# A change to a kernel

A Trainium2 kernel in raw Bass. Each change is traced through the code before it is run; then its result is given, and at the end why.

## The inputs

From the reference program:

~~~python
kernel_name = 'mk_xattn_ffn_d1_seqx_r8_f7d8eb'
~~~

The reference program's inputs, by name, type and shape:

~~~text
x: float32 [32, 56, 128]
ctx_1024: float32 [32, 1500, 128]
mask_BxSxS2_bf1: bool [32, 56, 1500]
L0_xattn_Wk: float32 [128, 128]
L0_xattn_bk: float32 [128]
L0_xattn_Wq: float32 [128, 128]
L0_xattn_bq: float32 [128]
L0_xattn_Wv: float32 [128, 128]
L0_xattn_bv: float32 [128]
L0_xattn_Wo: float32 [128, 128]
L0_xattn_bo: float32 [128]
L0_ffn_gate_w: float32 [128, 8]
L0_ffn_gate_b: float32 [8]
L0_ffn_w1: float32 [8, 128, 512]
L0_ffn_b1: float32 [8, 512]
L0_ffn_w2: float32 [8, 512, 128]
L0_ffn_b2: float32 [8, 128]
~~~

## The kernel

This version passes the check below. Parts that the changes do not touch are left out, as marked.

~~~python
from contextlib import ExitStack
import numpy as np
import concourse.bass as bass
from concourse import mybir
B, S, S2, D = 32, 56, 1500, 128
H, HD = 16, 8
E, FF, TOP_K = 8, 512, 2
CAP = int(1.25 * B * S / E)
SLOT_TILE = 96
SLOT_TILES = 3
SLOTS = SLOT_TILE * SLOT_TILES
PAD = 64
PAIRS = B // 2
GP = 2
GROUPS = PAIRS // GP
GT = GP * 2 * PAD
KEYS = S + 1
HP = H // 2
VW = 2 * (HD + 1)
FC = FF // 128
REC = D + 2
N_DST = TOP_K * B * S
FAR = 8192.0
GONE = -1.0e30
PRODUCTS = 6
STACK_WRITES = 7
KQ = 4
KCH = 25
N_KCH = S2 // KQ // KCH
def wait(eng, sem, value):
    if isinstance(value, int) and value <= 0:
        return
    eng.wait_ge(sem, value)
def hold(eng, passed):
    eng.sem_inc(passed, 1)
def build(nc, x, ctx, mask, wk, bk, wq, bq, wv, bv, wo, bo, gate_w, gate_b, w1, b1, w2, b2, out):
    f32, bf16, i32, u8 = mybir.dt.float32, mybir.dt.bfloat16, mybir.dt.int32, mybir.dt.uint8
    ALU, ACT, X = mybir.AluOpType, mybir.ActivationFunctionType, mybir.AxisListType.X
    add, sub, mult = ALU.add, ALU.subtract, ALU.mult
    with ExitStack() as stack:
        def sb(name, shape, dt=f32):
            return stack.enter_context(nc.sbuf_tensor(name, shape, dt))
        def sem(name):
            return stack.enter_context(nc.semaphore(name))
        def dram(name, shape, dt=f32):
            return nc.dram_tensor(name, shape, dt, kind="Internal").ap()
# ... lines 47 to 54 left out
        before = sb("before", [128, 128], bf16)
        valid = sb("valid", [128, 128], bf16)
# ... lines 57 to 70 left out
        xs = sb("xs", [128, PAIRS, D])
        x2 = sb("x2", [128, PAIRS, D])
# ... lines 73 to 85 left out
        stat1, mv1 = sb("stat1", [128, GP, 6]), sb("mv1", [128, GP, 2])
        ve1, rs1, nb1 = (sb(n, [128, GP]) for n in ("ve1", "rs1", "nb1"))
        xn = sb("xn", [128, GP, D])
        frontT = sb("frontT", [128, 2, GT])
        qk = sb("qk", [128, 2, GT])
        rest = sb("rest", [128, 2, GT])
        parts = sb("parts", [128, 2, 3, GT], bf16)
# ... lines 93 to 102 left out
        stat2, mv2 = sb("stat2", [128, GP, 6]), sb("mv2", [128, GP, 2])
        ve2, rs2, nb2 = (sb(n, [128, GP]) for n in ("ve2", "rs2", "nb2"))
        xn2 = sb("xn2", [128, GP, D])
        rec = sb("rec", [128, TOP_K, GP, REC])
        xn2T = sb("xn2T", [128, GT])
        logit = sb("logit", [128, GP, E])
        lmax = sb("lmax", [128, GP])
        prob = sb("prob", [128, GP, E])
# ... lines 111 to 116 left out
        taken = sb("taken", [128, GP, E], bf16)
        earlier = sb("earlier", [128, GP, E], bf16)
# ... lines 119 to 134 left out
        bank = [stack.enter_context(nc.psum_tensor(f"bank{i}", [128, 512], f32)) for i in range(8)]
        score_b = [[bank[0], bank[1]], [bank[2], bank[0]]]
        probT_b = bank[4:6]
        post_b, front_b, mix_b = bank[3], bank[6], bank[7]
        av_p = mix_b[:, 0:HP * VW]
        post_p = post_b[:, 0:GT]
        gate_p = post_b[:, GT:GT + GP * E]
        rank_p = mix_b[:, HP * VW:HP * VW + GP * E]
# ... lines 143 to 146 left out
        passed = {n: sem(f"passed_{n}") for n in ("dve", "pool")}
        cleared, const_step, const_done, bias_step, bias_done = (
            sem(n) for n in ("cleared", "const_step", "const_done", "bias_step", "bias_done"))
# ... lines 150 to 152 left out
        stat1_d, mv1_d, ve1_d, rs1_d, nb1_d, xn_d = (
            sem(n) for n in ("stat1_d", "mv1_d", "ve1_d", "rs1_d", "nb1_d", "xn_d"))
        frontT_d, frontT_ev, qk_d, qk_ev = (sem(n) for n in ("frontT_d", "frontT_ev", "qk_d", "qk_ev"))
        hi_d, rest_d, mid_d, lo_d = (sem(n) for n in ("hi_d", "rest_d", "mid_d", "lo_d"))
        vT_d, vT_ev, v_d, vals_d = (sem(n) for n in ("vT_d", "vT_ev", "v_d", "vals_d"))
        score_d, max_d, sub_d, exp_d = (sem(n) for n in ("score_d", "max_d", "sub_d", "exp_d"))
        probT_d, probT_ev, av_d, rden_d, y_d = (sem(n) for n in ("probT_d", "probT_ev", "av_d", "rden_d", "y_d"))
        yT_d, yT_ev, o_d, xbo_d, x2_d = (sem(n) for n in ("yT_d", "yT_ev", "o_d", "xbo_d", "x2_d"))
        stat2_d, mv2_d, ve2_d, rs2_d, nb2_d, xn2_d = (
            sem(n) for n in ("stat2_d", "mv2_d", "ve2_d", "rs2_d", "nb2_d", "xn2_d"))
        xn2T_d, xn2T_ev, gate_d, lsub_d, lexp_d = (sem(n) for n in ("xn2T_d", "xn2T_ev", "gate_d", "lsub_d", "lexp_d"))
        route, weight_d, taken_d, earlier_d, rank_d, place, rec_free, rec_d, recw_d, slot_d, disp_out = (
            sem(n) for n in ("route", "weight_d", "taken_d", "earlier_d", "rank_d", "place", "rec_free", "rec_d", "recw_d", "slot_d",
                             "disp_out"))
# ... lines 167 to 175 left out
        def pipeline(eng, it):
            first, last = 2, GROUPS - 3
            for g in range(-3, first):
                it(g, g)
            with eng.Fori(first, last) as g:
                it(g, first)
            for g in range(last, GROUPS + 2):
                it(g, g)
        def stages(s):
            return (s + 3 < GROUPS, 0 <= s + 2 < GROUPS, 0 <= s + 1 < GROUPS, 0 <= s < GROUPS,
                    0 <= s - 1 < GROUPS, 0 <= s - 2)
# ... lines 187 to 213 left out
            def load_context(tile, signal, t):
                sp.dma_start(tile[:], ctx_tiles[:, bass.ds(GP * t, GP), :]).then_inc(signal, 16)
# ... lines 216 to 222 left out
            def load_rest():
                sp.dma_start(b1_s[:], b1).then_inc(wb_in, 16)
                sp.dma_start(b2_s[:], b2.rearrange("e d -> (e d)").partition_broadcast(128)
                             .rearrange("p (e d) -> p e d", e=E)).then_inc(wb_in, 16)
                for i in range(2):
                    sp.dma_start(w1_s[i][:], w1v[i]).then_inc(we_in[i], 16)
                    sp.dma_start(w2_s[i][:], w2v[i]).then_inc(we_in[i], 16)
                sp.dma_start(slots_d.rearrange("(p a) r -> p (a r)", p=128),
                             zeros[:, 0:E * SLOTS * REC // 128]).then_inc(zero_out, 16)
                sp.dma_start(choice_d.rearrange("(p a) r -> p (a r)", p=128), zeros).then_inc(zero_out, 16)
# ... lines 233 to 260 left out
            def load_expert(e, i, first):
                if not first:
                    sp.wait_ge(xgT_d, e - 1)
                    sp.wait_ge(wgt_d, e - 1)
                    sp.wait_ge(dst_d, e - 1)
                sp.dma_start(xg[i][:], slots_v[e]).then_inc(xg_in[i], 16)
                if not first:
                    sp.wait_ge(down_d, SLOT_TILES * (e - 1))
                    sp.dma_start(w1_s[i][:], w1v[e]).then_inc(we_in[i], 16)
                    sp.dma_start(w2_s[i][:], w2v[e]).then_inc(we_in[i], 16)
# ... lines 271 to 294 left out
        def _(pool):
# ... lines 296 to 317 left out
            with pool.If(flag > 0):
# ... lines 319 to 333 left out
                for w in range(KQ):
                    gp.tensor_tensor(mean[:], mean[:], quarter[:, w, :], add).then_inc(slow_step, 1)
                    pool.wait_ge(slow_step, N_KCH * KCH + 2 + w)
                gp.tensor_scalar(mean[:], mean[:], 1.0 / S2, None, mult).then_inc(slow_step, 1)
                pool.wait_ge(slow_step, N_KCH * KCH + 2 + KQ)
            pool.sem_inc(rec_free, 1)
            pool.dma_start(ctx_batches[:, S, :], mean[:]).then_inc(mean_out, 16)
            def it(g, s):
                norm, front, values, attn, router, dispatch = stages(s)
                if router:
                    pool.wait_ge(ve2_d, g)
                    gp.tensor_tensor(rs2[:], ve2[:], minus_half[:], ALU.pow).then_inc(rs2_d, 1)
                if front:
                    pool.wait_ge(hi_d, g + 3)
                    gp.tensor_tensor(rest[:], qk[:], parts[:, :, 0, :], sub).then_inc(rest_d, 1)
                if norm:
                    pool.wait_ge(ve1_d, g + 4)
                    gp.tensor_tensor(rs1[:], ve1[:], minus_half[:], ALU.pow).then_inc(rs1_d, 1)
                if front:
                    pool.wait_ge(mid_d, g + 3)
                    pool.wait_ge(rest_d, g + 3)
                    gp.tensor_tensor(parts[:, :, 2, :], rest[:], parts[:, :, 1, :], sub).then_inc(lo_d, 1)
                if dispatch:
                    pool.wait_ge(rec_d, 2 * (g - 1))
                    pool.wait_ge(recw_d, g - 1)
                    pool.wait_ge(slot_d, g - 1)
# ... lines 360 to 362 left out
                    for p in range(GP):
                        for k in range(TOP_K):
                            gp.indirect_dma_start(
                                out=slots_d, out_offset=bass.IndirectOffsetOnAxis(ap=slot_i[:, k, p:p + 1], axis=0),
                                in_=rec[:, k, p, :], in_offset=None, bounds_check=E * SLOTS - 1,
                                oob_is_err=False).then_inc(disp_out, 16)
                if front:
                    if s == -2:
                        pool.wait_ge(x_in, 32)
                        pool.wait_ge(bo_in, 16)
                    t = g + 2
                    gp.tensor_tensor(x2[:, bass.ds(GP * t, GP), :], xs[:, bass.ds(GP * t, GP), :],
                                     bo_s[:].unsqueeze(1).broadcast_to([128, GP, D]), add).then_inc(xbo_d, 1)
                if dispatch:
                    pool.wait_ge(disp_out, 64 * (g - 1))
                    pool.sem_inc(rec_free, 1)
            pipeline(pool, it)
            def send(e, i):
                if isinstance(e, int) and e == 0:
                    pool.wait_ge(zero_out, 16)
                pool.wait_ge(ow_d, e + 1)
                hold(pool, passed["pool"])
                for t in range(SLOT_TILES):
                    gp.indirect_dma_start(
                        out=choice_d, out_offset=bass.IndirectOffsetOnAxis(ap=dst_i[i][:, t:t + 1], axis=0),
                        in_=ow[i][:, t, :], in_offset=None, bounds_check=N_DST - 1,
                        oob_is_err=False).then_inc(comb_out[i], 16)
# ... lines 390 to 395 left out
        def _(act):
            sc = nc.scalar
            def it(g, s):
                norm, front, values, attn, router, dispatch = stages(s)
                def exponentials(p, i):
                    act.wait_ge(sub_d, 4 * g + 2 * p + i + 1)
                    heads = probs[p][:, 8 * i:8 * i + 8, 0:KEYS]
                    sc.activation(heads, heads, ACT.Exp).then_inc(exp_d, 1)
                def evacuate(p):
                    for i in range(2):
                        act.wait_ge(probT_d, 4 * g + 2 * p + i + 1)
                        sc.activation(probsT[p][:, 4 * i:4 * i + 4, :].rearrange("a h q -> a (h q)"), probT_b[i][:],
                                      ACT.Copy).then_inc(probT_ev, 1)
                def normalise(to, tiles, t, scale, shift, done):
                    for p in range(GP):
                        sc.activation(to[:, p, :], tiles[:, GP * t + p, :], ACT.Identity, bias=shift[:, p:p + 1],
                                      scale=scale[:, p:p + 1]).then_inc(done, 1)
                if router:
                    act.wait_ge(yT_d, g)
                    sc.activation(yT[:], post_p, ACT.Copy).then_inc(yT_ev, 1)
                if front:
                    act.wait_ge(frontT_d, g + 3)
                    sc.activation(frontT[:].rearrange("p a t -> p (a t)"), front_b[:], ACT.Copy).then_inc(frontT_ev, 1)
                if attn:
                    exponentials(0, 0)
                    exponentials(0, 1)
                if dispatch:
                    act.wait_ge(rec_free, g - 1)
                    act.wait_ge(xn2_d, GP * (g - 1))
                    sc.activation(rec[:, :, :, 0:D], xn2[:].unsqueeze(1).broadcast_to([128, TOP_K, GP, D]), ACT.Copy)\
                        .then_inc(rec_d, 1)
                    sc.activation(rec[:, :, :, D + 1], dest[:, :, bass.ds(GP * (g - 2), GP)], ACT.Copy)\
                        .then_inc(rec_d, 1)
                if attn:
                    evacuate(0)
                if front:
                    if s == -2:
                        act.wait_ge(bqs_done, 1)
                        act.wait_ge(w_in, 64)
                    act.wait_ge(qk_d, g + 3)
                    wait(act, lo_d, g + 2)
                    sc.activation(qk[:, 0, :], front_b[:, 0:GT], ACT.Identity, bias=bqs[:],
                                  scale=float(1.0 / np.sqrt(np.float32(HD)))).then_inc(qk_ev, 1)
                    sc.activation(qk[:, 1, :], front_b[:, GT:2 * GT], ACT.Identity, bias=bk_s[:])\
                        .then_inc(qk_ev, 1)
                    act.wait_ge(qk_ev, 2 * (g + 3))
                    wait(act, parts_out, 16 * STACK_WRITES * (g + 2))
                    sc.activation(parts[:, :, 0, :], qk[:], ACT.Copy).then_inc(hi_d, 1)
                if router:
                    act.wait_ge(nb2_d, g)
                    wait(act, xn2T_d, g - 1)
                    if dispatch:
                        act.wait_ge(rec_d, 2 * (g - 1) - 1)
                    normalise(xn2, x2, g - 1, rs2, nb2, xn2_d)
                if attn:
                    exponentials(1, 0)
                    exponentials(1, 1)
                if values:
                    act.wait_ge(vT_d, g + 2)
                    for n in range(2):
                        sc.activation(ctxvT[:, :, n, :], front_b[:, 0:GT].rearrange("p (b k) -> p b k", k=PAD),
                                      ACT.Copy).then_inc(vT_ev, 1)
                if router:
                    act.wait_ge(xn2T_d, g)
                    sc.activation(xn2T[:], post_p, ACT.Copy).then_inc(xn2T_ev, 1)
                if front:
                    act.wait_ge(rest_d, g + 3)
                    sc.activation(parts[:, :, 1, :], rest[:], ACT.Copy).then_inc(mid_d, 1)
                if attn:
                    evacuate(1)
                if router:
                    act.wait_ge(lsub_d, g)
                    sc.activation(prob[:], logit[:], ACT.Exp).then_inc(lexp_d, 1)
                if norm:
                    act.wait_ge(nb1_d, g + 4)
                    wait(act, frontT_d, g + 3)
                    normalise(xn, xs, g + 3, rs1, nb1, xn_d)
            pipeline(act, it)
            act.wait_ge(wb_in, 32)
            def expert(e, i):
                act.wait_ge(xgT_d, e + 1)
                sc.activation(xgT[i][:], probT_b[i][:, 0:SLOTS], ACT.Copy).then_inc(xgT_ev, 1)
                for f in (0, 2):
                    act.wait_ge(up_d, FC * e + f + 1)
                    sc.activation(hid[i][:, f, :], bank[f][:, 0:SLOTS], ACT.Relu, bias=b1_s[:, e, f:f + 1])\
                        .then_inc(hid_a, 1)
# ... lines 482 to 485 left out
        def _(dve):
# ... lines 487 to 524 left out
            def stats(t, tiles, stat, stat_d):
                for p in range(GP):
                    ve.bn_stats(stat[:, p, :], tiles[:, GP * t + p, :]).then_inc(stat_d, 1)
            def mean_variance(t, stat, mv, stat_d, mv_d):
                wait(dve, stat_d, GP * (t + 1))
                hold(dve, passed["dve"])
                for p in range(GP):
                    ve.bn_aggr(mv[:, p, :], stat[:, p, :]).then_inc(mv_d, 1)
            def add_eps(t, mv, vee, mv_d, ve_d):
                wait(dve, mv_d, GP * (t + 1))
                ve.tensor_scalar(vee[:], mv[:, :, 1], 1e-5, None, add).then_inc(ve_d, 1)
            def shift(t, mv, rs, nb, rs_d, nb_d):
                wait(dve, rs_d, t + 1)
                ve.scalar_tensor_tensor(nb[:], mv[:, :, 0], -1.0, rs[:], mult, mult).then_inc(nb_d, 1)
            def clear_buffers():
                dve.wait_ge(w_in, 64)
                ve.tensor_scalar(bqs[:], bq_s[:], float(1.0 / np.sqrt(np.float32(HD))), None, mult)\
                    .then_inc(bqs_done, 1)
                ve.memset(chosen[:], 0.0).then_inc(all_clear, 1)
                for p in range(GP):
                    ve.memset(probs[p][:], 0.0)
                ve.memset(earlier[:], 0.0).then_inc(cleared, 1)
                ve.memset(vals[:], 0.0).then_inc(cleared, 1)
                dve.wait_ge(cleared, 5)
                ve.memset(vals[0:PAD, :, :, HD], 1.0)
                ve.memset(vals[PAD:128, :, :, VW - 1], 1.0).then_inc(cleared, 1)
            def it(g, s):
                norm, front, values, attn, router, dispatch = stages(s)
                def maxima(p, i):
                    dve.wait_ge(score_d, 4 * g + 2 * p + i + 1)
                    ve.reduce_max(row_max[:, p, 8 * i:8 * i + 8],
                                  score_b[p][i][:].rearrange("q (h k) -> q h k", k=PAD)[:, :, 0:KEYS], X)\
                        .then_inc(max_d, 1)
                def less_maxima(p, i):
                    if i == 0:
                        wait(dve, probT_d, 4 * (g - 1) + 2 * p + 2)
                    dve.wait_ge(max_d, 4 * g + 2 * p + i + 1)
                    ve.tensor_tensor(probs[p][:, 8 * i:8 * i + 8, 0:KEYS],
                                     score_b[p][i][:].rearrange("q (h k) -> q h k", k=PAD)[:, :, 0:KEYS],
                                     row_max[:, p, 8 * i:8 * i + 8].unsqueeze(2).broadcast_to([128, 8, KEYS]), sub)\
                        .then_inc(sub_d, 1)
                def divide(p, t):
                    dve.wait_ge(av_d, 2 * t + p + 1)
                    heads = av_p.rearrange("q (h d) -> q h d", d=HD + 1)
                    ve.reciprocal(rden[:, p, :], heads[:, :, HD]).then_inc(rden_d, 1)
                    dve.wait_ge(rden_d, 2 * t + p + 1)
                    ve.tensor_tensor(y[:, p, :].rearrange("q (h d) -> q h d", d=HD), heads[:, :, 0:HD],
                                     rden[:, p, :].unsqueeze(2).broadcast_to([128, H, HD]), mult).then_inc(y_d, 1)
                def values_in(j):
                    if s == 0 and j == 0:
                        dve.wait_ge(wl_in, 80)
                    dve.wait_ge(v_d, g + 1)
                    wait(dve, av_d, 2 * g)
                    half = slice(PAD * j, PAD * (j + 1))
                    ve.tensor_tensor(
                        vals[half, :, :, (HD + 1) * j:(HD + 1) * j + HD],
                        front_b[half, :].rearrange("k (b h two d) -> k b h two d", b=2 * GP, two=2, d=HD)[:, :, :, j, :],
                        bv_s[half, :].rearrange("k (h two d) -> k h two d", two=2, d=HD)[:, :, j, :]
                        .unsqueeze(1).broadcast_to([PAD, 2 * GP, HP, HD]), add).then_inc(vals_d, 1)
                def per_tile(ap):
                    return ap.unsqueeze(2).broadcast_to([128, GP, E])
                def ranks():
                    t = g - 2
                    dve.wait_ge(rank_d, t + 1)
                    rank = rank_p.rearrange("q (p e) -> q p e", e=E)
                    ve.tensor_scalar(over[:], rank, CAP + 0.5, FAR, ALU.is_gt, mult).then_inc(place, 1)
                    ve.tensor_tensor(slot_e[:], rank, slot_base[:].unsqueeze(1).broadcast_to([128, GP, E]), add)\
                        .then_inc(place, 1)
                    ve.tensor_tensor(earlier[:, 0, :], earlier[:, 1, :], taken[:, 1, :], add).then_inc(earlier_d, 1)
                def slots_of_experts():
                    dve.wait_ge(place, 4 * (g - 2) + 2)
                    ve.tensor_tensor(slot_e[:], slot_e[:], over[:], add).then_inc(place, 1)
                def slots_of_choices():
                    dve.wait_ge(place, 4 * (g - 2) + 3)
                    ve.tensor_tensor(slot_k[:], onehot[:], slot_e[:].unsqueeze(1)
                                     .broadcast_to([128, TOP_K, GP, E]), mult).then_inc(place, 1)
                def slots():
                    dve.wait_ge(place, 4 * (g - 1))
                    dve.wait_ge(rec_free, g - 1)
                    dve.wait_ge(weight_d, g - 1)
                    ve.tensor_copy(rec[:, :, :, D], weight[:]).then_inc(recw_d, 1)
                    with nc.allow_low_precision(reason="slots are whole numbers, summed in float32"):
                        ve.reduce_sum(slot_i[:], slot_k[:], X).then_inc(slot_d, 1)
                def residual():
                    dve.wait_ge(o_d, g)
                    dve.wait_ge(xbo_d, g)
                    tiles = x2[:, bass.ds(GP * (g - 1), GP), :].rearrange("q p d -> q (p d)")
                    ve.tensor_tensor(tiles, tiles, post_p, add).then_inc(x2_d, 1)
                if router:
                    divide(1, g - 1)
                if s == -2:
                    clear_buffers()
                if attn:
                    values_in(0)
                    values_in(1)
                    maxima(0, 0)
                    less_maxima(0, 0)
                    maxima(0, 1)
                    less_maxima(0, 1)
                if router:
                    residual()
                if attn:
                    maxima(1, 0)
                if router:
                    dve.wait_ge(x2_d, g)
                    hold(dve, passed["dve"])
                    stats(g - 1, x2, stat2, stat2_d)
                if dispatch:
                    ranks()
                if router:
                    mean_variance(g - 1, stat2, mv2, stat2_d, mv2_d)
                if dispatch:
                    slots_of_experts()
                if router:
                    add_eps(g - 1, mv2, ve2, mv2_d, ve2_d)
                if attn:
                    less_maxima(1, 0)
                if dispatch:
                    slots_of_choices()
# ... lines 644 to 649 left out
                if attn:
                    less_maxima(1, 1)
                if norm:
                    stats(g + 3, xs, stat1, stat1_d)
                    mean_variance(g + 3, stat1, mv1, stat1_d, mv1_d)
                if attn:
                    divide(0, g)
                if norm:
                    add_eps(g + 3, mv1, ve1, mv1_d, ve1_d)
                    if not attn:
                        shift(g + 3, mv1, rs1, nb1, rs1_d, nb1_d)
                if router:
                    t = g - 1
                    steps = [0]
                    def step(ins):
                        steps[0] += 1
                        ins.then_inc(route, 1)
                    def after():
                        dve.wait_ge(route, ROUTE * t + steps[0])
                    dve.wait_ge(gate_d, g)
                    step(ve.tensor_tensor(logit[:], gate_p.rearrange("q (p e) -> q p e", e=E),
                                          gb_s[:].unsqueeze(1).broadcast_to([128, GP, E]), add))
                    after()
                    step(ve.reduce_max(lmax[:], logit[:], X))
                    after()
                    ve.tensor_tensor(logit[:], logit[:], per_tile(lmax[:]), sub).then_inc(lsub_d, 1)
                if norm and attn:
                    shift(g + 3, mv1, rs1, nb1, rs1_d, nb1_d)
                if router:
                    dve.wait_ge(lexp_d, g)
                    step(ve.reduce_sum(esum[:], prob[:], X))
                    after()
                    step(ve.reciprocal(esum[:], esum[:]))
                    after()
                    step(ve.tensor_tensor(prob[:], prob[:], per_tile(esum[:]), mult))
                    after()
                    hold(dve, passed["dve"])
                    for p in range(GP):
                        step(ve.max(top[:, p, :], prob[:, p, :]))
                    after()
                    hold(dve, passed["dve"])
                    for p in range(GP):
                        step(ve.max_index(top_i[:, p, :], top[:, p, :], prob[:, p, :]))
                    step(ve.tensor_tensor(topsum[:], top[:, :, 0], top[:, :, 1], add))
                    after()
                    step(ve.tensor_tensor(onehot[:], expert_no[:].unsqueeze(1).unsqueeze(1)
                                          .broadcast_to([128, TOP_K, GP, E]),
                                          top_i[:, :, 0:TOP_K].rearrange("q p k -> q k p").unsqueeze(3)
                                          .broadcast_to([128, TOP_K, GP, E]), ALU.is_equal))
                    step(ve.reciprocal(topsum[:], topsum[:]))
                    after()
                    ve.tensor_tensor(taken[:], onehot[:, 0], onehot[:, 1], add).then_inc(taken_d, 1)
                    ve.tensor_tensor(weight[:], top[:, :, 0:TOP_K].rearrange("q p k -> q k p"),
                                     topsum[:].unsqueeze(1).broadcast_to([128, TOP_K, GP]), mult).then_inc(weight_d, 1)
                    dve.wait_ge(taken_d, g)
                    wait(dve, earlier_d, 2 * t)
                    ve.tensor_tensor(earlier[:, 1, :], earlier[:, 0, :], taken[:, 0, :], add).then_inc(earlier_d, 1)
                    assert steps[0] == ROUTE, steps
            ROUTE = 12
            pipeline(dve, it)
            def weights_and_places(e, i, first=False):
                dve.wait_ge(xg_in[i], 8 * (e - i) + 16)
                if not first:
                    dve.wait_ge(comb_out[i], 8 * SLOT_TILES * (e - i))
                ve.tensor_copy(weight_s[i][:], xg[i][:, :, D]).then_inc(wgt_d, 1)
                ve.tensor_scalar(far_s[i][:], xg[i][:, :, D + 1], 0.5, FAR, ALU.is_lt, mult).then_inc(far_d, 1)
                dve.wait_ge(far_d, e + 1)
                ve.scalar_tensor_tensor(dst_i[i][:], xg[i][:, :, D + 1], -1.0, far_s[i][:], add, add).then_inc(dst_d, 1)
            def expert(e, i, more=True, first=False):
                for f in (1, 3):
                    dve.wait_ge(up_d, FC * e + f + 1)
# ... lines 721 to 750 left out
        def _(pe):
# ... lines 752 to 755 left out
            def it(g, s):
                norm, front, values, attn, router, dispatch = stages(s)
                def scores(p, i):
                    wait(pe, sub_d, 4 * g + ((0, -2), (-1, 1))[p][i])
                    rows = bias[:, GP * g + p, :].unsqueeze(1).broadcast_to([128, 8, PAD])
                    mm(score_b[p][i][:], ident_b[:], rows, start=True, stop=False, skip_group_check=True)
                    for h in range(8):
                        for j in range(2):
                            cols = slice(128 * p + PAD * j, 128 * p + PAD * (j + 1))
                            last = mm(score_b[p][i][PAD * j:PAD * (j + 1), PAD * h:PAD * (h + 1)],
                                      q6[:, 8 * i + h, cols], k6[:, 8 * i + h, cols], start=False, stop=True,
                                      skip_group_check=True)
                    last.then_inc(score_d, 1)
                def transpose_probs(p):
                    for i in range(2):
                        pe.wait_ge(exp_d, 4 * g + 2 * p + i + 1)
                        wait(pe, probT_ev, 4 * g + 2 * p + i - 1)
                        for h in range(4):
                            hp = 4 * i + h
                            last = tr(probT_b[i][:, 128 * h:128 * (h + 1)],
                                      probs[p][:, 2 * hp:2 * hp + 2, :].rearrange("q h k -> q (h k)"), ident[:])
                        last.then_inc(probT_d, 1)
                def mix_values(p):
                    pe.wait_ge(probT_ev, 4 * g + 2 * p + 2)
                    pe.wait_ge(vals_d, 2 * (g + 1))
                    wait(pe, y_d, 2 * g + p)
                    if dispatch:
                        pe.wait_ge(place, 4 * (g - 2) + 2)
                    for j in range(2):
                        for hp in range(HP):
                            last = mm(av_p[PAD * j:PAD * (j + 1), VW * hp:VW * (hp + 1)],
                                      probsT[p][:, hp, PAD * j:PAD * (j + 1)], vals[:, GP * p + j, hp, :],
                                      start=True, stop=True, skip_group_check=True)
                    last.then_inc(av_d, 1)
                if s == -2:
                    pe.wait_ge(w_in, 64)
                def transpose_to_post(tile):
                    for p in range(GP):
                        last = tr(post_p[:, 128 * p:128 * (p + 1)], tile[:, p, :], ident[:])
                    return last
                if attn:
                    if s == 0:
                        pe.wait_ge(bias_done, 1)
                        pe.wait_ge(cleared, 6)
                    pe.wait_ge(stacks_in, 32 * (g + 1))
                    scores(0, 0)
                if router:
                    pe.wait_ge(y_d, 2 * g)
                    transpose_to_post(y).then_inc(yT_d, 1)
                if attn:
                    scores(0, 1)
                if dispatch:
                    pe.wait_ge(earlier_d, 2 * (g - 2) + 1)
                    pe.wait_ge(y_d, 2 * g if attn else 2 * GROUPS)
                    mm(rank_p, before[:], taken[:].rearrange("q p e -> q (p e)"), start=True, stop=False)
                    mm(rank_p, valid[:], earlier[:].rearrange("q p e -> q (p e)"), start=False, stop=True)\
                        .then_inc(rank_d, 1)
                if front:
                    pe.wait_ge(xn_d, GP * (g + 3))
                    pe.wait_ge(ctxk_in, 16 * (g + 3))
                    wait(pe, vals_d, 2 * (g + 1))
                    for p in range(GP):
                        tr(front_b[:, 128 * p:128 * (p + 1)], xn[:, p, :], ident[:])
                        last = tr(front_b[:, GT + 128 * p:GT + 128 * (p + 1)], ctxk[:, p, :], ident[:])
                    last.then_inc(frontT_d, 1)
                if attn:
                    scores(1, 0)
# ... lines 823 to 829 left out
                    last.then_inc(o_d, 1)
                if attn:
                    scores(1, 1)
                if attn:
                    transpose_probs(0)
                if front:
                    pe.wait_ge(frontT_ev, g + 3)
                    mm(front_b[:, 0:GT], wq_s[:], frontT[:, 0, :], start=True, stop=True)
                    mm(front_b[:, GT:2 * GT], wk_s[:], frontT[:, 1, :], start=True, stop=True).then_inc(qk_d, 1)
                if attn:
                    mix_values(0)
                if router:
                    pe.wait_ge(xn2_d, GP * g)
                    transpose_to_post(xn2).then_inc(xn2T_d, 1)
                if attn:
                    transpose_probs(1)
                if values:
                    if front:
                        pe.wait_ge(qk_ev, 2 * (g + 3))
                    else:
                        wait(pe, vals_d, 2 * (g + 1))
                    pe.wait_ge(ctxv_in, 16 * (g + 2))
                    for p in range(GP):
                        last = tr(front_b[:, 128 * p:128 * (p + 1)], ctxv[:, p, :], ident[:])
                    last.then_inc(vT_d, 1)
                if router:
                    pe.wait_ge(xn2T_ev, g)
                    for p in range(GP):
                        last = mm(gate_p[:, E * p:E * (p + 1)], xn2T[:, 128 * p:128 * (p + 1)], gw_s[:],
                                  start=True, stop=True)
                    last.then_inc(gate_d, 1)
                if values:
                    if s == -1:
                        pe.wait_ge(wl_in, 80)
                    pe.wait_ge(vT_ev, 2 * (g + 2))
                    for b in range(2 * GP):
                        last = mm(front_b[:, D * b:D * (b + 1)], ctxvT[:, b, :, :].rearrange("c n k -> c (n k)"),
                                  wv_s[:], start=True, stop=True)
                    last.then_inc(v_d, 1)
                if attn:
                    mix_values(1)
            pipeline(pe, it)
            def transpose_slots(e, i):
                pe.wait_ge(xg_in[i], 8 * (e - i) + 16)
                wait(pe, xgT_ev, e - 1)
                for t in range(SLOT_TILES):
                    last = tr(probT_b[i][:, SLOT_TILE * t:SLOT_TILE * (t + 1)], xg[i][:, t, 0:D],
                              ident[0:SLOT_TILE, 0:SLOT_TILE])
                last.then_inc(xgT_d, 1)
            def expert(e, i, more):
                pe.wait_ge(we_in[i], 16 * (e - i) + 32)
                pe.wait_ge(xgT_ev, e + 1)
                wait(pe, hid_a, 2 * e)
                wait(pe, hid_v, 2 * e)
                for f in range(FC):
# ... lines 885 to 905 left out
def kernel(x, ctx_1024, mask_BxSxS2_bf1, L0_xattn_Wk, L0_xattn_bk, L0_xattn_Wq, L0_xattn_bq, L0_xattn_Wv,
# ... lines 907 to 910 left out
    def by_feature(a):
        a = np.asarray(a)
        return np.ascontiguousarray(a.reshape(*a.shape[:-1], H, HD).swapaxes(-1, -2).reshape(a.shape))
# ... lines 914 to 925 left out
    ins, feed = [], {}
    for name, a in arrays.items():
        a = np.ascontiguousarray(a)
        feed[f"{name}_in"] = a
        ins.append(nc.dram_tensor(f"{name}_in", a.shape, mybir.dt.from_np(a.dtype), kind="ExternalInput").ap())
    out = nc.dram_tensor("out", (B, S, D), mybir.dt.float32, kind="ExternalOutput").ap()
# ... lines 932 to 934 left out
~~~

## The check

Each version is built for the chip and then run in the instruction-level simulator with its race detector on. The run must end, and the outputs must be finite and agree with the reference within bounds. A version can fail by a data race, a semaphore race, a deadlock, NaN or inf, wrong values, a read of memory that it has not written, or a refusal by the build. The simulator fills memory that was never written with NaN and refuses most reads of bytes that still belong to an earlier tile. The race detector takes semaphore waits and drains, with what follows from them, as order. Queue order serves between TensorE's matmuls and transposes, except in the row-tile case below; on another engine it does not order a compute instruction's write after an earlier compute instruction's read, whatever the distance. It also counts as data races, when nothing orders them, two engines on one PSUM bank and 32-partition quadrant, reads included; two matmuls from different row tiles of one tiling mode into one bank and quadrant; and two Pool instructions in which different Q7 cores both read or both write the same 16 partitions, the cores being counted from each operand's start partition. A wait on an engine's compute instruction covers its earlier compute instructions. Most reads of SBUF or PSUM bytes last written under another tensor's name are refused, padding included.

## Change 1, to the kernel above

~~~diff
--- before.py
+++ after.py
@@ -343,16 +343,9 @@
                 if router:
                     pool.wait_ge(ve2_d, g)
                     gp.tensor_tensor(rs2[:], ve2[:], minus_half[:], ALU.pow).then_inc(rs2_d, 1)
-                if front:
-                    pool.wait_ge(hi_d, g + 3)
-                    gp.tensor_tensor(rest[:], qk[:], parts[:, :, 0, :], sub).then_inc(rest_d, 1)
                 if norm:
                     pool.wait_ge(ve1_d, g + 4)
                     gp.tensor_tensor(rs1[:], ve1[:], minus_half[:], ALU.pow).then_inc(rs1_d, 1)
-                if front:
-                    pool.wait_ge(mid_d, g + 3)
-                    pool.wait_ge(rest_d, g + 3)
-                    gp.tensor_tensor(parts[:, :, 2, :], rest[:], parts[:, :, 1, :], sub).then_inc(lo_d, 1)
                 if dispatch:
                     pool.wait_ge(rec_d, 2 * (g - 1))
                     pool.wait_ge(recw_d, g - 1)
@@ -366,6 +359,13 @@
                                 out=slots_d, out_offset=bass.IndirectOffsetOnAxis(ap=slot_i[:, k, p:p + 1], axis=0),
                                 in_=rec[:, k, p, :], in_offset=None, bounds_check=E * SLOTS - 1,
                                 oob_is_err=False).then_inc(disp_out, 16)
+                if front:
+                    pool.wait_ge(hi_d, g + 3)
+                    gp.tensor_tensor(rest[:], qk[:], parts[:, :, 0, :], sub).then_inc(rest_d, 1)
+                if front:
+                    pool.wait_ge(mid_d, g + 3)
+                    pool.wait_ge(rest_d, g + 3)
+                    gp.tensor_tensor(parts[:, :, 2, :], rest[:], parts[:, :, 1, :], sub).then_inc(lo_d, 1)
                 if front:
                     if s == -2:
                         pool.wait_ge(x_in, 32)
@@ -413,12 +413,6 @@
                 if router:
                     act.wait_ge(yT_d, g)
                     sc.activation(yT[:], post_p, ACT.Copy).then_inc(yT_ev, 1)
-                if front:
-                    act.wait_ge(frontT_d, g + 3)
-                    sc.activation(frontT[:].rearrange("p a t -> p (a t)"), front_b[:], ACT.Copy).then_inc(frontT_ev, 1)
-                if attn:
-                    exponentials(0, 0)
-                    exponentials(0, 1)
                 if dispatch:
                     act.wait_ge(rec_free, g - 1)
                     act.wait_ge(xn2_d, GP * (g - 1))
@@ -426,8 +420,23 @@
                         .then_inc(rec_d, 1)
                     sc.activation(rec[:, :, :, D + 1], dest[:, :, bass.ds(GP * (g - 2), GP)], ACT.Copy)\
                         .then_inc(rec_d, 1)
+                if front:
+                    act.wait_ge(frontT_d, g + 3)
+                    sc.activation(frontT[:].rearrange("p a t -> p (a t)"), front_b[:], ACT.Copy).then_inc(frontT_ev, 1)
+                if attn:
+                    exponentials(0, 0)
+                    exponentials(0, 1)
                 if attn:
                     evacuate(0)
+                if attn:
+                    exponentials(1, 0)
+                    exponentials(1, 1)
+                if router:
+                    act.wait_ge(nb2_d, g)
+                    wait(act, xn2T_d, g - 1)
+                    if dispatch:
+                        act.wait_ge(rec_d, 2 * (g - 1) - 1)
+                    normalise(xn2, x2, g - 1, rs2, nb2, xn2_d)
                 if front:
                     if s == -2:
                         act.wait_ge(bqs_done, 1)
@@ -442,30 +451,21 @@
                     wait(act, parts_out, 16 * STACK_WRITES * (g + 2))
                     sc.activation(parts[:, :, 0, :], qk[:], ACT.Copy).then_inc(hi_d, 1)
                 if router:
-                    act.wait_ge(nb2_d, g)
-                    wait(act, xn2T_d, g - 1)
-                    if dispatch:
-                        act.wait_ge(rec_d, 2 * (g - 1) - 1)
-                    normalise(xn2, x2, g - 1, rs2, nb2, xn2_d)
-                if attn:
-                    exponentials(1, 0)
-                    exponentials(1, 1)
+                    act.wait_ge(xn2T_d, g)
+                    sc.activation(xn2T[:], post_p, ACT.Copy).then_inc(xn2T_ev, 1)
+                if attn:
+                    evacuate(1)
                 if values:
                     act.wait_ge(vT_d, g + 2)
                     for n in range(2):
                         sc.activation(ctxvT[:, :, n, :], front_b[:, 0:GT].rearrange("p (b k) -> p b k", k=PAD),
                                       ACT.Copy).then_inc(vT_ev, 1)
                 if router:
-                    act.wait_ge(xn2T_d, g)
-                    sc.activation(xn2T[:], post_p, ACT.Copy).then_inc(xn2T_ev, 1)
+                    act.wait_ge(lsub_d, g)
+                    sc.activation(prob[:], logit[:], ACT.Exp).then_inc(lexp_d, 1)
                 if front:
                     act.wait_ge(rest_d, g + 3)
                     sc.activation(parts[:, :, 1, :], rest[:], ACT.Copy).then_inc(mid_d, 1)
-                if attn:
-                    evacuate(1)
-                if router:
-                    act.wait_ge(lsub_d, g)
-                    sc.activation(prob[:], logit[:], ACT.Exp).then_inc(lexp_d, 1)
                 if norm:
                     act.wait_ge(nb1_d, g + 4)
                     wait(act, frontT_d, g + 3)
@@ -571,10 +571,11 @@
                     ve.tensor_tensor(y[:, p, :].rearrange("q (h d) -> q h d", d=HD), heads[:, :, 0:HD],
                                      rden[:, p, :].unsqueeze(2).broadcast_to([128, H, HD]), mult).then_inc(y_d, 1)
                 def values_in(j):
-                    if s == 0 and j == 0:
+                    if s == -1 and j == 0:
                         dve.wait_ge(wl_in, 80)
-                    dve.wait_ge(v_d, g + 1)
-                    wait(dve, av_d, 2 * g)
+                        dve.wait_ge(cleared, 6)
+                    dve.wait_ge(v_d, g + 2)
+                    wait(dve, av_d, 2 * (g + 1))
                     half = slice(PAD * j, PAD * (j + 1))
                     ve.tensor_tensor(
                         vals[half, :, :, (HD + 1) * j:(HD + 1) * j + HD],
@@ -610,101 +611,115 @@
                     dve.wait_ge(xbo_d, g)
                     tiles = x2[:, bass.ds(GP * (g - 1), GP), :].rearrange("q p d -> q (p d)")
                     ve.tensor_tensor(tiles, tiles, post_p, add).then_inc(x2_d, 1)
-                if router:
-                    divide(1, g - 1)
-                if s == -2:
-                    clear_buffers()
-                if attn:
-                    values_in(0)
-                    values_in(1)
-                    maxima(0, 0)
-                    less_maxima(0, 0)
-                    maxima(0, 1)
-                    less_maxima(0, 1)
-                if router:
-                    residual()
-                if attn:
-                    maxima(1, 0)
-                if router:
-                    dve.wait_ge(x2_d, g)
-                    hold(dve, passed["dve"])
-                    stats(g - 1, x2, stat2, stat2_d)
-                if dispatch:
-                    ranks()
-                if router:
-                    mean_variance(g - 1, stat2, mv2, stat2_d, mv2_d)
-                if dispatch:
-                    slots_of_experts()
-                if router:
-                    add_eps(g - 1, mv2, ve2, mv2_d, ve2_d)
-                if attn:
-                    less_maxima(1, 0)
-                if dispatch:
-                    slots_of_choices()
-                if attn:
-                    maxima(1, 1)
-                if dispatch:
-                    slots()
-                if router:
-                    shift(g - 1, mv2, rs2, nb2, rs2_d, nb2_d)
-                if attn:
-                    less_maxima(1, 1)
-                if norm:
-                    stats(g + 3, xs, stat1, stat1_d)
-                    mean_variance(g + 3, stat1, mv1, stat1_d, mv1_d)
-                if attn:
-                    divide(0, g)
-                if norm:
-                    add_eps(g + 3, mv1, ve1, mv1_d, ve1_d)
-                    if not attn:
-                        shift(g + 3, mv1, rs1, nb1, rs1_d, nb1_d)
-                if router:
-                    t = g - 1
-                    steps = [0]
-                    def step(ins):
-                        steps[0] += 1
-                        ins.then_inc(route, 1)
-                    def after():
-                        dve.wait_ge(route, ROUTE * t + steps[0])
-                    dve.wait_ge(gate_d, g)
+                def step(ins):
+                    ins.then_inc(route, 1)
+                def after(t, steps):
+                    dve.wait_ge(route, ROUTE * t + steps)
+                def logits(t):
+                    dve.wait_ge(gate_d, t + 1)
                     step(ve.tensor_tensor(logit[:], gate_p.rearrange("q (p e) -> q p e", e=E),
                                           gb_s[:].unsqueeze(1).broadcast_to([128, GP, E]), add))
-                    after()
+                    after(t, 1)
                     step(ve.reduce_max(lmax[:], logit[:], X))
-                    after()
+                    after(t, 2)
                     ve.tensor_tensor(logit[:], logit[:], per_tile(lmax[:]), sub).then_inc(lsub_d, 1)
-                if norm and attn:
-                    shift(g + 3, mv1, rs1, nb1, rs1_d, nb1_d)
-                if router:
-                    dve.wait_ge(lexp_d, g)
+                def experts_probs(t):
+                    dve.wait_ge(lexp_d, t + 1)
                     step(ve.reduce_sum(esum[:], prob[:], X))
-                    after()
+                    after(t, 3)
                     step(ve.reciprocal(esum[:], esum[:]))
-                    after()
+                    after(t, 4)
                     step(ve.tensor_tensor(prob[:], prob[:], per_tile(esum[:]), mult))
-                    after()
+                    after(t, 5)
                     hold(dve, passed["dve"])
                     for p in range(GP):
                         step(ve.max(top[:, p, :], prob[:, p, :]))
-                    after()
+                def two_greatest(t):
+                    after(t, 5 + GP)
                     hold(dve, passed["dve"])
                     for p in range(GP):
                         step(ve.max_index(top_i[:, p, :], top[:, p, :], prob[:, p, :]))
                     step(ve.tensor_tensor(topsum[:], top[:, :, 0], top[:, :, 1], add))
-                    after()
+                def choices(t):
+                    after(t, 6 + 2 * GP)
                     step(ve.tensor_tensor(onehot[:], expert_no[:].unsqueeze(1).unsqueeze(1)
                                           .broadcast_to([128, TOP_K, GP, E]),
                                           top_i[:, :, 0:TOP_K].rearrange("q p k -> q k p").unsqueeze(3)
                                           .broadcast_to([128, TOP_K, GP, E]), ALU.is_equal))
                     step(ve.reciprocal(topsum[:], topsum[:]))
-                    after()
+                def weights(t):
+                    after(t, 8 + 2 * GP)
                     ve.tensor_tensor(taken[:], onehot[:, 0], onehot[:, 1], add).then_inc(taken_d, 1)
                     ve.tensor_tensor(weight[:], top[:, :, 0:TOP_K].rearrange("q p k -> q k p"),
                                      topsum[:].unsqueeze(1).broadcast_to([128, TOP_K, GP]), mult).then_inc(weight_d, 1)
-                    dve.wait_ge(taken_d, g)
+                def add_earlier(t):
+                    dve.wait_ge(taken_d, t + 1)
                     wait(dve, earlier_d, 2 * t)
                     ve.tensor_tensor(earlier[:, 1, :], earlier[:, 0, :], taken[:, 0, :], add).then_inc(earlier_d, 1)
-                    assert steps[0] == ROUTE, steps
+                if s == -2:
+                    clear_buffers()
+                if attn:
+                    maxima(0, 0)
+                if dispatch:
+                    two_greatest(g - 2)
+                if attn:
+                    less_maxima(0, 0)
+                if dispatch:
+                    choices(g - 2)
+                if attn:
+                    maxima(0, 1)
+                if dispatch:
+                    weights(g - 2)
+                if attn:
+                    less_maxima(0, 1)
+                if dispatch:
+                    add_earlier(g - 2)
+                if router:
+                    residual()
+                if attn:
+                    maxima(1, 0)
+                if router:
+                    dve.wait_ge(x2_d, g)
+                    hold(dve, passed["dve"])
+                    stats(g - 1, x2, stat2, stat2_d)
+                if norm:
+                    stats(g + 3, xs, stat1, stat1_d)
+                if dispatch:
+                    ranks()
+                if router:
+                    mean_variance(g - 1, stat2, mv2, stat2_d, mv2_d)
+                if norm:
+                    mean_variance(g + 3, stat1, mv1, stat1_d, mv1_d)
+                if dispatch:
+                    slots_of_experts()
+                if router:
+                    add_eps(g - 1, mv2, ve2, mv2_d, ve2_d)
+                if norm:
+                    add_eps(g + 3, mv1, ve1, mv1_d, ve1_d)
+                if attn:
+                    less_maxima(1, 0)
+                if dispatch:
+                    slots_of_choices()
+                if attn:
+                    maxima(1, 1)
+                if dispatch:
+                    slots()
+                if router:
+                    shift(g - 1, mv2, rs2, nb2, rs2_d, nb2_d)
+                if attn:
+                    less_maxima(1, 1)
+                if norm:
+                    shift(g + 3, mv1, rs1, nb1, rs1_d, nb1_d)
+                if attn:
+                    divide(0, g)
+                if router:
+                    logits(g - 1)
+                    experts_probs(g - 1)
+                if attn:
+                    divide(1, g)
+                if values:
+                    values_in(0)
+                    values_in(1)
             ROUTE = 12
             pipeline(dve, it)
             def weights_and_places(e, i, first=False):
@@ -804,12 +819,6 @@
                     transpose_to_post(y).then_inc(yT_d, 1)
                 if attn:
                     scores(0, 1)
-                if dispatch:
-                    pe.wait_ge(earlier_d, 2 * (g - 2) + 1)
-                    pe.wait_ge(y_d, 2 * g if attn else 2 * GROUPS)
-                    mm(rank_p, before[:], taken[:].rearrange("q p e -> q (p e)"), start=True, stop=False)
-                    mm(rank_p, valid[:], earlier[:].rearrange("q p e -> q (p e)"), start=False, stop=True)\
-                        .then_inc(rank_d, 1)
                 if front:
                     pe.wait_ge(xn_d, GP * (g + 3))
                     pe.wait_ge(ctxk_in, 16 * (g + 3))
@@ -830,6 +839,12 @@
                     last.then_inc(o_d, 1)
                 if attn:
                     scores(1, 1)
+                if dispatch:
+                    pe.wait_ge(earlier_d, 2 * (g - 2) + 1)
+                    pe.wait_ge(y_d, 2 * g if attn else 2 * GROUPS)
+                    mm(rank_p, before[:], taken[:].rearrange("q p e -> q (p e)"), start=True, stop=False)
+                    mm(rank_p, valid[:], earlier[:].rearrange("q p e -> q (p e)"), start=False, stop=True)\
+                        .then_inc(rank_d, 1)
                 if attn:
                     transpose_probs(0)
                 if front:
@@ -858,6 +873,8 @@
                         last = mm(gate_p[:, E * p:E * (p + 1)], xn2T[:, 128 * p:128 * (p + 1)], gw_s[:],
                                   start=True, stop=True)
                     last.then_inc(gate_d, 1)
+                if attn:
+                    mix_values(1)
                 if values:
                     if s == -1:
                         pe.wait_ge(wl_in, 80)
@@ -866,8 +883,6 @@
                         last = mm(front_b[:, D * b:D * (b + 1)], ctxvT[:, b, :, :].rearrange("c n k -> c (n k)"),
                                   wv_s[:], start=True, stop=True)
                     last.then_inc(v_d, 1)
-                if attn:
-                    mix_values(1)
             pipeline(pe, it)
             def transpose_slots(e, i):
                 pe.wait_ge(xg_in[i], 8 * (e - i) + 16)
~~~

### Trace

1. The hunks, in the diff's order.
- Pool: the `rest` and `lo` instructions (`rest`, `parts`, waits `hi_d`, `mid_d`, `rest_d`) move below `rs1` and below the dispatch DMAs.
- ACT: `rec` goes before `frontT`; `exponentials(1,*)` and `normalise(xn2...)` go before `qk`; `xn2T`, `evacuate(1)`, `ctxvT`, `prob` and mid are reordered.
- DVE `values_in`: now for group g+1, with `v_d` g+2, `av_d` 2(g+1) and an extra `cleared` 6.
- DVE `it`: the router is cut into functions, and `two_greatest` to `add_earlier` run one iteration later with t = g-2. `divide(1, g)` and `values_in` end the iteration. The `xs` stats interleave with the `x2` stats, and `shift(g+3)` has one place.
- PE: the `rank_p` matmuls (bank 7) go after `scores(1,1)`; `mix_values(1)` goes before the v matmuls into `front_b` (bank 6).

2. Sizes: PAIRS = 16, GROUPS = 8. `it` runs s = -3..1 unrolled, then a loop g = 2..4 with s = 2, then s = 5..9. norm holds for s ≤ 4, front for -2..5, values for -1..6, attn for 0..7, router for 1..8, dispatch for 2..9.

3. Route counts. logits makes 2, experts_probs 3 + GP = 5 (total 7), two_greatest 2 + 1 (10), choices 2 (12). The waits `5 + GP` = 7, `6 + 2 * GP` = 10 and `8 + 2 * GP` = 12 agree, and ROUTE stays 12. For t = 0, steps 1..7 run at g = 1 and 8..12 at g = 2, before `logits(1)`. The count is sound.

4. Do the values carried across iterations survive? `prob` is rewritten by ACT after `act.wait_ge(lsub_d, g)`, a DVE instruction later than `two_greatest(g-2)`. `top` is rewritten in `experts_probs(g-1)`, after route waits that cover `weights(g-2)`. `onehot` is read by `slot_k`, closed by `dve.wait_ge(place, 4 * (g - 1))`. `weight` is read by the `recw_d` copy; the later `after(t, 1)` covers it before the next write. `taken` is read by PE (closed by `rank_d`) and by the `earlier[:, 0]` add (closed by the later place waits).

5. `earlier_d`: add_earlier gives 2t+1 and ranks 2t+2. At g = 2 the wait is 0, at g = 3 it is 2, at g = 9 it is 14. PE waits 2(g-2)+1. These agree.

6. Bank 7: rank matmuls wait `y_d` 2g, given by `divide(1, g-1)` at the end of iteration g-1. mix_values waits `place` 4(g-2)+2 before overwriting. At g = 9 `earlier_d` 15 follows the rank reads of g = 8. No engine pair meets there.

7. Does `values_in` overwrite `vals` under a reader? `wait(dve, av_d, 2 * (g + 1))` covers both mix_values of group g, and PE now issues `mix_values(1)` before the v matmuls, so no cycle arises. PE's `wait(pe, vals_d, 2 * (g + 1))` still guards `front_b`, since group g was added at the end of iteration g-1. At s = -1 `cleared` 6 orders the memsets.

8. Deadlock at a middle trip, g = 3. PE runs scores to `scores(1,1)` (needs `sub_d` 13), then rank (needs `add_earlier(1)`, before DVE's residual). DVE reaches `less_maxima(1,1)` needing only rank, `rec_free` 2 and Pool's `rs2`. ACT then does `exponentials(1,*)`, xn2, qk and xn2T, each fed by PE work earlier in its own order. Pool's dispatch waits `slot_d` 2, which precedes hi in no cycle: ACT's mid waits `rest_d`, and Pool's rest waits hi, given earlier on ACT. No cycle is visible. SP's body is partly left out.

9. Pool's own buffers after the move. `rest` rewritten: ACT's hi comes after `wait(act, lo_d, g + 2)`, which covers Pool's lo and ACT's earlier mid. `parts[:, :, 2, :]` rewritten: ACT waits `parts_out` before hi. Both close through `hi_d`.

10. What else did the old `hi_d` wait cover on Pool? It stood before `gp.tensor_tensor(rs1[:], ve1[:], minus_half[:], ALU.pow)`. `rs1` is a single `[128, GP]` buffer that ACT reads as `scale=scale[:, p:p + 1]` in `normalise(xn, xs, g + 3, rs1, nb1, xn_d)`, the last ACT work of an iteration. Question: is the next `rs1` write still ordered after that read?

11. Old code at s = -2: Pool waited `hi_d` 1, an ACT instruction of iteration -2, later on ACT's strict FIFO than `normalise` of group 0 in iteration -3. So the `rs1` write for group 1 followed the read. DVE's `shift` writes `nb1` after `rs1_d` 2, hence was covered too.

12. New code at s = -2: Pool's first wait is `pool.wait_ge(ve1_d, g + 4)`, value 2. That comes from DVE's `add_eps(1, ...)`. DVE in iteration -3 waited `stat1_d`, `mv1_d` and `rs1_d` 1; in iteration -2 it waits `w_in`, `cleared` 5, `stat1_d` 4 and `mv1_d` 4. None of these follows ACT's `xn_d` increments. `w_in` is DMA input. The other `cleared` increments are in constants code left out, which is set-up and cannot be placed on ACT after its first pipeline iteration by any printed line.

13. Step 12 leans on set-up for `cleared`; s = -1 needs no such reliance. Pool there waits `ve1_d` 3. Its preceding waits in iteration -2, besides `ve1_d` 2 and its own `rest_d` 1, are `hi_d` 1 and `mid_d` 1, both ACT instructions of iteration -2 that come before that iteration's `normalise` of group 1, and also `x_in` and `bo_in`. DVE in iteration -1 reaches `add_eps(2)` after only its own `stat1_d` 6 and `mv1_d` 6 and the earlier `rs1_d` 2; `values_in` with `v_d` stands at the iteration's end, after it. So Pool writes `rs1` for group 2, and after `rs1_d` 3 DVE writes `nb1`, with nothing ordering either after ACT's reads for group 1.

14. Is the steady state closed? At s = 0, PE's `pe.wait_ge(xn_d, GP * (g + 3))` precedes `scores(1, 0)`, whose `score_d` 4g+3 DVE awaits in `maxima(1, 0)` before `add_eps(g + 3)`. From s = 0 on, the order exists. Only the prologue lacks it.

15. Weighing: the Trainium skill's overview says that engines run in parallel and synchronise only through semaphores, so the lost `hi_d` edge leaves ACT's read of `rs1`/`nb1` unordered with Pool's and DVE's next writes at s = -2 and s = -1. The missing edge exists on every schedule and is met in the prologue; if the timing also overlapped, wrong scales would follow, but the detector would speak first. The forecast is a data race.

Verdict before the run: it fails with a data race (chance of passing: 5 in 100).

### Result

The version failed with a data race.

~~~text
RaceCondition: Single-core race (core 0)
WRITE(rs1) without proper synchronization with prior op READ(rs1) which is Activation instruction #1, but this WRITE is only synchronized with Activation instructions through #0.
Prior Instruction I-680 : ACT Activation wait:S[nb1_d]>=1 out=[dt.float32@xn_set:[[256, 128], [1, 128]]] in=[dt.float32@xs_set:[[2048, 128], [1, 128]], dt.float32@nb1_set:[[2, 128], [1, 1]], dt.float32@rs1_set:[[2, 128], [1, 1]], 0] func=ActivationFunctionType.Identity  update:S[xn_d]++1
Current Instruction I-422 :  PL TensorTensor wait:S[ve1_d]>=2 out=[dt.float32@rs1_set:[[2, 128], [1, 2]]] in=[dt.float32@ve1_set:[[2, 128], [1, 2]], dt.float32@minus_half_set:[[2, 128], [1, 2]]] op=AluOpType.pow  update:S[rs1_d]++1
~~~

## Trying a fix

Steps 12 and 13 found this fault. WRITE(rs1), I-422, waits only for ve1_d>=2 at g = -2. Activation instruction #1, I-680, is the first read of normalise for group 0; the second read's xn_d increment brings the count to 2 and needs a Pool wait.

~~~diff
--- before.py
+++ after.py
@@ -345,4 +345,5 @@
                     gp.tensor_tensor(rs2[:], ve2[:], minus_half[:], ALU.pow).then_inc(rs2_d, 1)
                 if norm:
+                    wait(pool, xn_d, GP * (g + 3))
                     pool.wait_ge(ve1_d, g + 4)
                     gp.tensor_tensor(rs1[:], ve1[:], minus_half[:], ALU.pow).then_inc(rs1_d, 1)
~~~

After iteration g-1 ACT has raised xn_d to GP * (g + 3), so the wait covers both reads of rs1 and nb1; DVE's nb1 write follows through rs1_d. At g = -3 the helper skips the zero. ACT's earlier normalise needs nothing from Pool's current iteration, so no cycle arises. The recounted prologue and bank orders hold. The remaining risk is a second fault in the large reorder, perhaps through a left-out line. Chance of passing: 85 in 100.

The patched version passed the check.

The pass confirms the missing edge at s = -2, and the same wait closes s = -1 with the value 4. It does not prove either trip alone, and the patched version was not run on a chip. The patch cures the fault and keeps the whole change. It gives up the overlap of Pool's `rs1` write with ACT's previous `normalise`, which was the hazard itself; from s = 0 on, that order already existed.

## Why change 1 failed

The deciding rule, in the check's text, is that two engines are ordered only by semaphore waits and drains, with what follows from them; the Trainium skill's overview says that engines synchronise only through semaphores. Before the change `pool.wait_ge(hi_d, g + 3)` stood above the `rs1` write and covered the previous `normalise` on ACT. A chip has the same unordered pair, so an early Pool write could give group 0 wrong scales (not run).

The trace in hindsight. Steps 10 to 12 decided it. Step 12 rested on left-out `cleared` code; the message settles that no such wait gave the order.

Step 8 is false in "needing only rank, `rec_free` 2 and Pool's `rs2`": at g = 3 DVE also waits for `o_d` 3, `xbo_d` 3, `weight_d` 2, `score_d` and `probT_d` before `less_maxima(1,1)`. The pass of the patched version settles that no deadlock follows in the simulator.

The second place, s = -1 in step 13, has the same gap by the code; the message does not name it. Step 14's claim from s = 0 holds: `xn_d` 6, then `score_d` 3, then `ve1_d` 4.

To carry over. When a wait moves later on a queue, list each buffer that instructions now ahead of it read or write, and check in every trip, the prologue trips with other stages off included, which wait still covers the other engine's last conflicting access.
